# A change to a kernel

A Trainium2 kernel in raw Bass for eight cores. Each change is traced through the code before it is run; then its result is given, and at the end why.

## The inputs

The reference program's inputs, by name, type and shape, before any split over the cores:

~~~text
L0_attn_x: float32 [4, 2048, 2048]
L0_attn_Wq: float32 [2048, 1024]
L0_attn_Wk: float32 [2048, 1024]
L0_attn_Wkg1: float32 [2048, 16]
L0_attn_Wkg2: float32 [16, 1024]
L0_attn_bkg2: float32 [1024]
L0_attn_Wv: float32 [2048, 2048]
L0_attn_Wg: float32 [2048, 2048]
L0_attn_bg: float32 [2048]
L0_attn_Wo: float32 [2048, 2048]
L0_ffn_w_gate: float32 [8192, 2048]
L0_ffn_w_up: float32 [8192, 2048]
L0_ffn_w_down: float32 [2048, 8192]
~~~

## The kernel

This version passes the check below. Parts that the changes do not touch are left out, as marked.

~~~python
import contextlib
import numpy as np
import concourse.bass as bass
import concourse.mybir as mybir
from concourse.bass_utils import run_bass_kernel_spmd
F32 = mybir.dt.float32
BF16 = mybir.dt.bfloat16
FP16 = mybir.dt.float16
FP8 = mybir.dt.float8e4
I8T = mybir.dt.int8
AF = mybir.ActivationFunctionType
OP = mybir.AluOpType
AX = mybir.AxisListType
D = 2048
H = 8
DV = 256
CH = 128
TOK = 1024
NCH = TOK // CH
# ... lines 20 to 31 left out
    return np.ascontiguousarray(h, np.float32)
def tile_cols(w, m=128):
    di, no = w.shape
    t = w.reshape(di // 128, 128, no // m, m).transpose(2, 1, 0, 3)
    return np.ascontiguousarray(t.reshape(no // m * 128, di // 128 * m))
HS = 0.125
# ... lines 38 to 44 stand in the diff
    def __call__(self, instr, sem=None):
        sem = self.sem if sem is None else sem
        self.n[sem.name] = self.n.get(sem.name, 0) + 1
        self.last = (sem, self.n[sem.name])
        instr.then_inc(sem, 1)
        return self.last
# ... lines 51 to 66 left out
STEPS_GU = gate_up_order()
# ... lines 68 to 83 left out
        self.i, self.slot, self.what, self.step = i, i % RING, what, step
# ... lines 85 to 91 left out
def entry_table():
# ... lines 93 to 119 left out
    for eng in SUMS_ATT:
        add_sum(eng, (0, 1, 2))
    pe, dma, nd, sd = 0.0, 0.0, 0, None
    for s, (kind, oc, grps) in enumerate(STEPS_GU):
# ... lines 124 to 129 left out
        while n < len(grps) and s >= NS - 2:
# ... lines 131 to 133 left out
            elif sums_left["d"] and not sums_left["u"] and dma + JOB <= pe:
# ... lines 135 to 137 left out
            elif sd and not sums_left["d"] and s > sd + 3 and dma + JOB + COPY <= pe:
# ... lines 139 to 165 left out
ENTS, ENT_AT, JOBS = entry_table()
SUMS, FJOBS = JOBS[:len(SUMS_ATT)], JOBS[len(SUMS_ATT):]
def sums_done(kind, eng):
    return max([j.count for j in JOBS if j.entry is None and j.eng == eng and
# ... lines 170 to 259 left out
    return (u // 4, u % 4) if u < 8 else (2 + u % 2, (u - 8) // 2)
RU, B4, n_ru, n_b4 = {}, {}, 0, 0
for d in range(5):
    for c in range(NCH):
        us = [("v", d, c)] + ([("s", d, 0), ("s", d, 1)] if c == 1 else []) if d < 4 else []
        for u in us + ([("g", d - 1, c)] if d else []):
# ... lines 266 to 273 stand in the diff
    B4[("o", h, vh)] = n_b4
    n_b4 += 1
def pj(g, j):
    return 15 - j if g else j
def build():
    nc = bass.Bass("TRN2", target_bir_lowering=False)
    din = lambda name, shape: nc.dram_tensor(name, shape, F32, kind="ExternalInput").ap()
# ... lines 281 to 283 left out
    wk = din("wk", [2 * 128, 16 * 512])
# ... lines 285 to 295 left out
    c_f = din("c_f", [128, 272])
# ... lines 297 to 301 left out
    RA = lambda name, shape, dt: top.enter_context(nc.sbuf_tensor(name, shape, dt))
    SEM = lambda name: top.enter_context(nc.semaphore(name))
    hi_t = RA("hi_t", [128, 384], FP16)
    cf_t = RA("cf_t", [128, 272], F32)
# ... lines 306 to 313 left out
    rstdo = RA("rstdo", [128, 2 * NCH], F32)
# ... lines 315 to 326 left out
    idf_t, ones_t, bg_c = cf_t[:, 0:128], cf_t[:, 128:256], cf_t[:, 256:272]
# ... lines 328 to 332 left out
    KB = 1024
    O_X, O_R, O_P0, O_K, O_Q0, O_Q1 = 0, 32 * KB, 64 * KB, 96 * KB, 128 * KB, 144 * KB
    O_W, O_M = 160 * KB, 184 * KB
    assert BASE + O_M + 20 * KB <= nc.sbuf_usable_end
    def AT(name, shape, dt, off):
        return nc.alloc_sbuf_tensor_at(name, shape, dt, offset=BASE + off)
    P2 = [AT("P2_0", [128, 64, 512], FP16, O_P0), AT("P2_1", [128, 64, 512], FP16, O_X)]
    x_res = AT("x_res", [128, NCH, D], BF16, O_X)
    xq = [AT(f"xq{g}", [128, 16, 512], BF16, (O_Q0, O_Q1)[g]) for g in range(2)]
    wfb = [AT(f"wfb{i}", [128, D], F32, off) for i, off in enumerate(
        [O_W + 8 * KB * i for i in range(3)] + [O_X + 8 * KB * i for i in range(4)] + [O_M + 8 * KB])]
    tq = [AT(f"tq{i}", [128, 16, 128], FP8, O_M + 2 * KB * ((i - 2) % RING + (4 if i < 2 else 0)))
          for i in range(RING)]
    sig_scr = [AT(f"sig_scr{i}", [128, 512], FP16, O_M + (8 + i) * KB) for i in range(4)]
    bc_g = [AT(f"bc_g{i}", [128, 512], F32, O_M + (12 + 2 * i) * KB) for i in range(2)]
    wk_t = AT("wk_t", [128, 16, 1024], BF16, O_X)
    xT = AT("xT", [128, 16, 1024], BF16, O_R)
    Z = AT("Z", [128, H, 16, 128], BF16, O_P0)
    UL = AT("UL", [128, 256], FP16, O_P0)
    xh_pre = AT("xh_pre", [128, NCH, D], BF16, O_K)
    kp = AT("kp", [128, NCH, 1024], BF16, O_Q0)
    bk_tmp = AT("bk_tmp", [65, 1024], F32, O_Q0)
# ... lines 355 to 361 stand in the diff
    wkg1_t = AT("wkg1_t", [128, 16, 16], BF16, O_M + 18 * KB + 512)
    im_t = AT("im_t", [128, 256], BF16, O_M + 19 * KB)
    dl = AT("dl", [128, H * NCH], F32, O_M + 19 * KB + 512)
    bso = AT("bso", [128, 2 * NCH, 6], F32, O_M + 18 * KB)
    mvo = AT("mvo", [128, 2 * NCH, 2], F32, O_M + 18 * KB + 512)
    idb_t, mask_t = im_t[:, 0:128], im_t[:, 128:256]
    kq = AT("kq", [128, H, NCH, 2, CH], BF16, O_K)
    o_h = AT("o_h", [128, H, NCH, DV], FP16, O_K)
    wq_s = [AT(f"wq_s{i}", [128, 16, 128], BF16, O_Q0 + 4 * KB * i) for i in range(4)]
    gkln = AT("gkln", [128, 1024], FP16, O_Q1)
    gkc = AT("gkc", [128, NCH, CH], F32, O_Q1 + 2 * KB)
    e1 = AT("e1", [128, 1024], BF16, O_Q1 + 6 * KB)
    e3 = AT("e3", [128, 1024], BF16, O_Q1 + 8 * KB)
    rmask = AT("rmask", [128, NCH, CH], FP16, O_Q1 + 10 * KB)
    wv_s = [AT(f"wv_s{i}", [128, 16, 2 * DV], BF16, off)
            for i, off in enumerate((O_X, O_Q0 + 4 * KB, O_P0, O_X))]
    wg_s = [AT(f"wg_s{i}", [128, 16, DV], BF16, O_X + 16 * KB + 8 * KB * i) for i in range(2)]
    P_T = [AT(f"P_T{g}", [128, 16, 512], BF16, (O_Q0, O_Q1)[g]) for g in range(2)]
    v_p = AT("v_p", [128, NCH, 2 * DV], BF16, O_M)
    ketm = AT("ketm", [128, 2, 2, 2, CH], BF16, O_M + 8 * KB)
    amT = AT("amT", [128, 2, 2, 2, CH], BF16, O_M + 10 * KB)
    T_s = [AT(f"T_s{i}", [128, 2, DV], F32, O_M + (12 + 2 * i) * KB) for i in range(2)]
    S_b = [AT(f"S_b{i}", [128, 2, DV], BF16, O_M + (16 + i) * KB) for i in range(2)]
    wo_s = [AT(f"wo_s{b}", [128, 16, 512], BF16, O_P0 + 16 * KB * b) for b in (1, 0, 2, 3)]
    a_t = [AT(f"a_t{c}", [128, D], FP16, O_M + 4 * KB * c) for c in range(CPG)]
    ps = [top.enter_context(nc.psum_tensor(f"ps{i}", [128, 512], F32)) for i in range(8)]
    psb = [t[:].bitcast(BF16) for t in ps]
    psh = [t[:].bitcast(FP16) for t in ps]
# ... lines 390 to 392 left out
    SLOTS = [xT_q + xh, xT_q + xh] + [
        [quad(P2[g], q) for q in range(16)] + [quad(xq[g], q).bitcast(FP16) for q in range(4)]
        for g in range(2)]
    XQ_DST = [[quad(xq[g], q) for q in range(4)] for g in range(2)] + [
        [SLOTS[2 + g][XF[2 + g].idx[q]].bitcast(BF16) for q in range(16)] for g in range(2)]
    y_t = [[SLOTS[2 + g][XF[2 + g].free[c]] for c in range(CPG)] for g in range(2)]
    late = [SLOTS[2][XF[2].idx[q]] for q in range(16)]
    x1_t = [[late[g * 4 + c].bitcast(BF16) for c in range(CPG)] for g in range(2)]
    out_t = [[late[8 + 2 * c + h].bitcast(F32) for h in range(2)] for c in range(CPG)]
# ... lines 402 to 414 stand in the diff
    s_wq = [SEM(f"wq_loaded{i}") for i in range(4)]
    s_qm, s_qe, s_ked = SEM("q_mm"), SEM("q_decayed"), SEM("k_decayed")
    s_wv, s_wg = [SEM(f"wv_loaded{i}") for i in range(4)], [SEM(f"wg_loaded{i}") for i in range(2)]
    s_rm, s_re = SEM("proj_mm"), SEM("proj_evacuated")
    s_sig2 = SEM("gate_sigmoid")
    s_b4, s_b4e = SEM("bank4_mm"), SEM("bank4_copied")
    s_am, s_amk = SEM("a_mm"), SEM("a_masked")
    s_kv, s_tu, s_sb = SEM("kv_mm"), SEM("state_updated"), SEM("state_bf")
# ... lines 423 to 428 left out
    s_wab, s_wav = SEM("weight_abs"), SEM("weight_abs_vector")
# ... lines 430 to 467 left out
            return tern_d[i * 128:(i + 1) * 128, :]
        r = 2 * i + "gu".index(kind)
        return tern_gu[r * 128:(r + 1) * 128, :]
    def int8_tile(x, i):
        buf = SLOTS[x.n][x.A[i % 4 // 2]].bitcast(I8T)
# ... lines 473 to 478 stand in the diff
        c = x_chunk(n)
        return t1p[n % 2][0:16, :] if n < 8 else t1o[0:16, c * 128:(c + 1) * 128]
    def tensor_program(t):
        t.wait_ge(s_cst[0], 16 * 5)
        t.wait_ge(s_set, 2)
        def x_transposes(n):
            t.wait_ge(s_lx, n + 1)
            for half in range(2):
                u = 2 * n + half
                if u >= 2:
                    t.wait_ge(s_xte, u - 1)
                for i in range(8):
                    j = half * 8 + i
                    mm = t.transpose(out=psb[4 + half][:, i * 128:(i + 1) * 128],
                                     in_=xhat_dst(n)[:, j * 128:(j + 1) * 128], identity=idb_t)
                mm.then_inc(s_xtp, 1)
        def gate1(n):
            c = x_chunk(n)
            t.wait_ge(s_xte, 2 * n + 2)
            if n >= 1:
                t.wait_ge(s_t1c, n)
            for j in range(16):
                mm = t.matmul(out=ps[7][0:16, 0:128], lhsT=wkg1_t[:, j, :],
                              rhs=xT[:, j, c * 128:(c + 1) * 128], start=(j == 0), stop=(j == 15))
            mm.then_inc(s_t1m, 1)
# ... lines 504 to 511 left out
        def suffix(n, half):
            w = 2 * n + half
            t.wait_ge(s_gk, w + 1)
            t.matmul(out=ps[2 + half][:, 0:512], lhsT=UL[:, 0:128],
                     rhs=gk[n % 2][:, half * 512:(half + 1) * 512], start=(n == 0), stop=True,
                     skip_group_check=True).then_inc(s_um, 1)
        def suffix_rest(n, half):
            w = 2 * n + half
            t.wait_ge(s_dec, w + 1)
            t.matmul(out=ps[2 + half][:, 0:512], lhsT=UL[:, 128:256],
# ... lines 522 to 567 stand in the diff
                t.wait_ge(s_t1c, 16)
            else:
                t.wait_ge(s_gkl, h)
            for half in range(2):
                mm = t.matmul(out=ps[4 + half][:, 0:512], lhsT=wkg2_t[:, h * 128:(h + 1) * 128],
# ... lines 573 to 575 left out
        for m in range(16):
            h, half = m // 2, m % 2
            t.wait_ge(s_ke, m - 3) if m >= 4 else t.wait_ge(s_ze, 29 + m)
            for j in range(16):
                mm = t.matmul(out=ps[m % 4][:, 0:512], lhsT=wk_t[:, j, h * 128:(h + 1) * 128],
# ... lines 581 to 597 left out
        def bank_free(r):
            if r >= 3:
                t.wait_ge(s_re, r - 2)
            elif r == 0:
# ... lines 602 to 632 left out
        def block(e, r):
            n, b = 4 * e + r, B4[("k", e, r)]
            t.wait_ge(s_ked, 2 * e + 2)
            if n == 0:
                t.wait_ge(s_gkl, H)
            t.wait_ge(s_b4e, b)
# ... lines 639 to 645 left out
                for hh in range(2):
                    mm = t.matmul(out=ps[3][:, (2 * i + hh) * 128:(2 * i + hh + 1) * 128],
                                  lhsT=kq[:, 2 * e + hh, 2 * r + i, 0, :],
                                  rhs=kq[:, 2 * e + hh, 2 * r + i, 1, :], start=True, stop=True)
            mm.then_inc(s_am, 1)
# ... lines 651 to 659 stand in the diff
            n, r = 8 * e + c, 4 * e + c // 2
            t.wait_ge(s_re, RU[("v", e, c)] + 1)
            if c < 7:
                if 7 * e + c >= 1:
                    t.wait_ge(s_tu, 2 * (7 * e + c))
                t.wait_ge(s_b4e, B4[("k", e, c // 2)] + 1)
# ... lines 666 to 682 left out
        for d in range(5):
            e, f = d - 1, d - 2
            for c in range(NCH):
                if e >= 0 and not (d == 4 and c == 7):
                    chunk(e, c)
                if d < 4:
                    values(d, c)
                    if c == 1:
                        state0(d, 0)
# ... lines 692 to 701 stand in the diff
                    gates(e, c)
        def wo_part(G, u, js):
            cb, ci = wo_order(G, u)
            for j in js:
                mm = t.matmul(out=ps[u % 4][:, 0:512],
# ... lines 707 to 713 left out
            t.wait_ge(s_we, 16 * G + u - 3)
            wo_part(G, u, range(16))
        t.wait_ge(s_re, n_ru)
        t.wait_ge(s_amk, 16)
        t.wait_ge(s_b4e, B4[("o", 5, 1)] + 1)
# ... lines 719 to 724 stand in the diff
        t.wait_ge(s_b4e, n_b4)
        for ci in range(CPG):
            wo_part(0, ci, range(12, 16))
        def weight_sums(n):
            t.wait_ge(s_sr, n + 1)
            t.wait_ge(s_oe, 4 * NCH) if n == 0 else t.wait_ge(s_bcc, 4 if n == 1 or DOWN_FIRST else 5)
            t.matmul(out=ps[7][:, 0:1], lhsT=ones_t, rhs=sred[:, 0:1], start=True,
                     stop=True).then_inc(s_sm, 1)
        bank16 = psh[4:7]
        max16, bank7 = psh[7], ps[7]
        def prep_transposes(x, c):
            t.wait_ge(s_xh, x.n * CPG + c + 1)
            if x.n == 0 and c == 0:
                t.wait_ge(s_b4e, n_b4)
                t.wait_ge(s_tu, 7 * H)
                t.wait_ge(s_oe, 4 * NCH)
# ... lines 741 to 836 left out
        for step in range(WO0 + 4, 0):
            beside(step)
            wo_unit(step >= WO1, step - (WO1 if step >= WO1 else WO0))
        for step in range(NSTEP):
# ... lines 841 to 845 left out
    def vector_program(v):
        own = Own(v, own_v)
# ... lines 848 to 852 left out
        def x_stats(n):
            v.wait_ge(s_xin[n % 2], 16 * (n // 2 + 1))
            if n >= 1:
                own.wait()
            for i in range(4):
                own(v.bn_stats(out=bst[:, 0, 6 * i:6 * i + 6],
                               in_=xin[n % 2][:, i * 512:(i + 1) * 512]))
            own.wait()
            if n >= 2:
                v.wait_ge(s_lx, n - 1)
            own(v.bn_aggr(out=mvx[:, n % 2, :], in_=bst[:, 0, :]), s_lv)
        def x_norm(n):
            v.wait_ge(s_lr, n + 1)
            if n >= 10:
                v.wait_ge(s_xtp, 2 * (n - 1))
            v.tensor_scalar(out=xhat_dst(n), in0=xin[n % 2][:], scalar1=mvx[:, n % 2, 0:1],
                            scalar2=rstdx[:, n % 2:n % 2 + 1], op0=OP.subtract,
                            op1=OP.mult).then_inc(s_lx, 1)
        def t1_copy(n):
            v.wait_ge(s_t1m, n + 1)
            if 2 <= n < 8:
                v.wait_ge(s_zm, 2 * (n - 1))
# ... lines 875 to 884 stand in the diff
                job_loaded(v, j)
                own(v.tensor_reduce(out=scol[:, j.col:j.col + 1], in_=wfb[j.slot][:], axis=AX.X,
                                    op=OP.add, apply_absolute_value=True), s_wav)
        x_stats(0)
        x_norm(0)
        v.wait_ge(s_cst[0], 16 * 5)
# ... lines 891 to 915 stand in the diff
        own(v.memset(rmask[:, :, 0:1], 0.0))
        own.wait()
        def decay_scan(h):
            v.wait_ge(s_gkl, h + 1)
            if h >= 1:
                v.wait_ge(s_e, h)
            v.tensor_tensor_scan(out=gkc[:].rearrange("p c f -> p (c f)"),
                                 data0=rmask[:].rearrange("p c f -> p (c f)"), data1=gkln[:],
                                 initial=0.0, op0=OP.mult, op1=OP.add).then_inc(s_sc, 1)
        decay_scan(0)
        for h in range(H):
# ... lines 927 to 929 left out
            for half in range(2):
                m = 2 * h + half
                v.wait_ge(s_qm, m + 1)
                v.tensor_tensor(out=kq[:, h, 4 * half:4 * half + 4, 1, :],
# ... lines 934 to 936 left out
                                op=OP.mult).then_inc(s_qe, 1)
            v.wait_ge(s_ke, 2 * h + 2)
            v.tensor_tensor(out=kq[:, h, :, 0, :], in0=kq[:, h, :, 0, :],
                            in1=e3[:].rearrange("p (c f) -> p c f", c=NCH),
                            op=OP.mult).then_inc(s_ked, 1)
# ... lines 942 to 951 left out
        def gates(e, n):
            r, h, oc, half = RU[("g", e, n)], 2 * e + n // 4, n // 2 % 2, n % 2
            dst = P_T[half][:, pj(half, 2 * h + oc), :]
            v.wait_ge(s_sig2, 8 * e + n + 1)
            v.scalar_tensor_tensor(out=dst, in0=ps[r % 3][:, 0:512],
                                   scalar=bg_c[:, 2 * h + oc:2 * h + oc + 1], in1=dst, op0=OP.add,
                                   op1=OP.mult).then_inc(s_re, 1)
        def block(e, r):
            n = 4 * e + r
            v.wait_ge(s_b4, B4[("k", e, r)] + 1)
            v.tensor_copy(out=ketm[:, n % 2].rearrange("p c h f -> p (c h f)"),
                          in_=psb[4][:, 0:512]).then_inc(s_b4e, 1)
            v.wait_ge(s_am, n + 1)
            v.tensor_tensor(out=amT[:, n % 2].rearrange("p c h f -> p (c h) f"),
                            in0=ps[3][:, 0:512].rearrange("p (c f) -> p c f", c=4),
                            in1=mask_t[:, None, :].to_broadcast([128, 4, CH]),
                            op=OP.mult).then_inc(s_amk, 1)
        def state_bf(e, c):
# ... lines 970 to 974 left out
            for hh in range(2):
                own.need(tok_T.get((e % 2, hh)))
                src, dst, col = T_s[e % 2][:, hh, :], S_b[n % 2][:, hh, :], 8 * (2 * e + hh) + c - 1
                if c == 0:
                    i = v.tensor_copy(out=dst, in_=src)
                else:
                    i = v.tensor_scalar(out=dst, in0=src, scalar1=dl[:, col:col + 1], scalar2=None,
                                        op0=OP.mult, op1=OP.bypass)
                tok_S[e % 2, hh] = own(i, s_sb)
        def state(e, c):
            v.wait_ge(s_kv, 7 * e + c + 1)
            for hh in range(2):
# ... lines 987 to 990 left out
                else:
                    i = v.scalar_tensor_tensor(out=T, in0=T, scalar=dl[:, col:col + 1], in1=kv,
                                               op0=OP.mult, op1=OP.add)
                tok_T[e % 2, hh] = own(i, s_tu)
        def o_stats(e, c):
            v.wait_ge(s_oe, 8 * e + c + 1)
            for hh in range(2):
                own(v.bn_stats(out=bso[:, 2 * c + hh, :], in_=o_h[:, 2 * e + hh, c, :]))
        def o_aggr(e):
            own.wait()
            if e >= 1:
# ... lines 1002 to 1010 stand in the diff
                own(i, s_on if n == 2 * NCH - 1 else None)
        def gate_o(h, vh):
            v.wait_ge(s_b4, B4[("o", h, vh)] + 1)
# ... lines 1014 to 1020 stand in the diff
            for c in range(NCH):
                if e >= 0 and c < 7:
                    state(e, c)
                    state_bf(e, c + 1)
                if d < 4:
                    values(d, c)
                    if c == 1:
                        state0(d, 0)
# ... lines 1029 to 1038 stand in the diff
                    o_stats(f, 7)
                    o_aggr(f)
                if e >= 0:
# ... lines 1042 to 1052 stand in the diff
        def wo_stats(G, u):
            cb, ci = wo_order(G, u)
            v.wait_ge(s_we, 16 * G + u + 1)
            a = a_t[ci % 2 if G else ci]
            own(v.bn_stats(out=bstw[:, ci, 6 * cb:6 * cb + 6], in_=a[:, cb * 512:(cb + 1) * 512]))
            if cb == 3:
                own.wait()
                own(v.bn_aggr(out=mvw[:, ci, :], in_=bstw[:, ci, :]), s_av)
        def x1_sum(G, ci):
            a = a_t[ci % 2 if G else ci]
            v.wait_ge(s_ar, 4 * G + ci + 1)
            tok = own(v.tensor_scalar(out=a[:], in0=a[:], scalar1=mvw[:, ci, 0:1],
                                      scalar2=rstdw[:, ci:ci + 1], op0=OP.subtract, op1=OP.mult))
# ... lines 1066 to 1076 left out
        def weight_scales(n):
            col = slice(n, n + 1)
            v.wait_ge(s_sm, n + 1)
            own(v.tensor_scalar(out=s_col[:, col], in0=ps[7][:, 0:1], scalar1=1.0 / (D * I8),
                                scalar2=EPS, op0=OP.mult, op1=OP.max))
            own.wait()
            own(v.tensor_scalar(out=s127[:, col], in0=s_col[:, col], scalar1=1.0 / 127.0,
                                scalar2=None, op0=OP.mult, op1=OP.bypass))
            own(v.reciprocal(out=is_col[:, col], in_=s_col[:, col]), s_sc2)
        weight_sums(0)
        bank7, max16 = ps[7], psh[7]
        written = [{} for _ in XF]
        scaled = [None] * len(XF)
        def clamp(e):
            v.wait_ge(s_wsc, e.job.count)
            wait_slot(v, e)
            if e.i == 2:
                v.wait_ge(s_x1, NCH)
# ... lines 1095 to 1103 left out
        def xhat(x, c):
# ... lines 1105 to 1107 left out
            v.tensor_scalar(out=xh[c], in0=x_res[:, x.n * CPG + c, :], scalar1=mv[:, c, 0:1],
                            scalar2=rstd[:, c:c + 1], op0=OP.subtract,
                            op1=OP.mult).then_inc(s_xh, 1)
# ... lines 1111 to 1135 left out
        def diag(x, i, col):
            d = SLOTS[x.n][x.M if i else x.spare].bitcast(F32)[:, 512:1024]
            own.wait()
            for c in range(CPG):
                own(v.tensor_scalar(out=d[:, c * 128:(c + 1) * 128], in0=idf_t,
                                    scalar1=col[:, c:c + 1], scalar2=None, op0=OP.mult,
                                    op1=OP.bypass), s_dg if c == CPG - 1 else None)
        def columns(x):
# ... lines 1144 to 1148 left out
            if x.n < 2:
                own(v.tensor_scalar(out=am1[g][:], in0=amx[:], scalar1=CW2 / HS, scalar2=EPS,
                                    op0=OP.mult, op1=OP.max))
# ... lines 1152 to 1154 left out
                own(v.tensor_scalar(out=kcol[:], in0=kcol[:], scalar1=127.0 * CW2 / HS, scalar2=None,
                                    op0=OP.mult, op1=OP.bypass))
                diag(x, 0, kcol)
                own(v.tensor_scalar(out=gcol[:], in0=am1[g][:], scalar1=s127[:, 0:1], scalar2=None,
                                    op0=OP.mult, op1=OP.bypass))
                diag(x, 1, gcol)
            else:
                own(v.tensor_tensor(out=amx[:], in0=amx[:], in1=am1[g][:], op=OP.mult))
                own.wait()
                own(v.tensor_scalar(out=gcol[:], in0=amx[:], scalar1=CW8 / HS, scalar2=EPS,
                                    op0=OP.mult, op1=OP.max))
# ... lines 1166 to 1168 left out
                own(v.tensor_tensor(out=kcol[:], in0=kcol[:], in1=am1[g][:], op=OP.mult))
                own.wait()
                own(v.tensor_scalar(out=kcol[:], in0=kcol[:], scalar1=127.0 * CW8 / HS, scalar2=None,
                                    op0=OP.mult, op1=OP.bypass))
                diag(x, 0, kcol)
                own(v.tensor_scalar(out=deq8[g][:], in0=gcol[:], scalar1=s127[:, 2:3], scalar2=None,
                                    op0=OP.mult, op1=OP.bypass))
        def bcast_copy(x, i):
            v.wait_ge(s_bc, x.b_bc + i + 1)
            dst = bc_g[x.n][:] if i else SLOTS[x.n][x.spare].bitcast(F32)[:, 0:512]
            tok = own(v.tensor_copy(out=dst, in_=bank7[:, 0:512]), s_bcc)
            if i == 0:
                scaled[x.n] = tok
        def quantise(x, i):
# ... lines 1183 to 1187 left out
            v.tensor_tensor(out=int8_tile(x, i).rearrange("p (j f) -> p j f", j=4),
                            in0=S[x.idx[i]].rearrange("p (j f) -> p j f", j=4),
                            in1=k.unsqueeze(1).to_broadcast([128, 4, 512]),
                            op=OP.mult).then_inc(s_q8, 1)
# ... lines 1192 to 1200 left out
        def final_sum(g, c):
            v.wait_ge(s_fr, g + 1)
            tok = own(v.tensor_scalar(out=y_t[g][c], in0=y_t[g][c], scalar1=mv[:, c, 0:1],
                                      scalar2=rstd[:, c:c + 1], op0=OP.subtract, op1=OP.mult))
# ... lines 1205 to 1240 left out
        def silu(keep):
            while len(pending) > keep:
# ... lines 1243 to 1245 left out
                silu_at[0] = own(v.tensor_tensor(out=P, in0=P, in1=sig_scr[n % 4][:], op=OP.mult), s_sg)
        silu_at, n_gate = [None], [0]
        def gate_up(step):
            kind, oc, _ = STEPS_GU[step]
            if step == FIRST_C:
                v.wait_ge(s_x1s, 16)
                for slot in range(3, 7):
                    wait_job(v, [j for j in JOBS if j.slot == slot][-1])
            if step in (FIRST_UP, NGU - 1):
                silu(0)
            for k, g in UNITS[step]:
                P = P2[g][:, oc, :]
                v.wait_ge(s_gu, k + 1)
                if kind == "g":
                    tok = own(v.tensor_tensor(out=P, in0=ps[k % 4][:, 0:512], in1=bc_g[g][:],
                                              op=OP.mult), s_gue)
# ... lines 1262 to 1264 left out
                else:
                    own.need(silu_at[0])
                    own(v.scalar_tensor_tensor(out=P, in0=ps[k % 4][:, 0:512], scalar=s127[:, 1:2],
                                               in1=P, op0=OP.mult, op1=OP.mult), s_gue)
        for step in range(WO0, 0):
# ... lines 1270 to 1275 left out
            wo_stats(int(step >= WO1), step - (WO1 if step >= WO1 else WO0))
        for step in range(NSTEP):
# ... lines 1278 to 1297 left out
    def scalar_program(s):
        own = Own(s, own_a)
        s.wait_ge(s_set, 1)
        sums = iter([j for j in SUMS if j.eng == "a"])
        def weight_abs(j):
            job_loaded(s, j)
            w = wfb[j.slot][:]
            s.activation(out=w, in_=w, func=AF.Abs,
                         accum_out=scol[:, j.col:j.col + 1]).then_inc(s_wab, 1)
        def sum_some(n):
            for _, j in zip(range(n), sums):
                weight_abs(j)
        def x_rstd(n):
            s.wait_ge(s_lv, n + 1)
            if n >= 2:
                s.wait_ge(s_lx, n - 1)
            own(s.activation(out=rstdx[:, n % 2:n % 2 + 1], in_=mvx[:, n % 2, 1:2], func=AF.Ln,
                             bias=EPS))
            own.wait()
            own(s.activation(out=rstdx[:, n % 2:n % 2 + 1], in_=rstdx[:, n % 2:n % 2 + 1],
                             func=AF.Exp, scale=-0.5), s_lr)
        def x_transposed(n):
            c = x_chunk(n)
# ... lines 1321 to 1327 stand in the diff
        def gate_ln(n, half):
            w = 2 * n + half
            s.wait_ge(s_zm, w + 1)
            own(s.activation(out=ps[6][:, 0:512], in_=ps[6][:, 0:512], func=AF.Exp, scale=-1.0))
            own.wait()
            if n >= 2:
                s.wait_ge(s_lm, 2 * (n - 1))
            s.activation(out=gk[n % 2][:, half * 512:(half + 1) * 512], in_=ps[6][:, 0:512],
                         func=AF.Ln, bias=1.0).then_inc(s_gk, 1)
# ... lines 1337 to 1374 stand in the diff
            if h == 0:
                s.wait_ge(s_lx, 16)
            else:
                s.wait_ge(s_sc, h)
            for half in range(2):
                own(s.activation(out=ps[4 + half][:, 0:512], in_=ps[4 + half][:, 0:512],
                                 func=AF.Exp, scale=-1.0))
# ... lines 1382 to 1386 left out
        def decays(h):
# ... lines 1388 to 1391 left out
            own(s.activation(out=e1[:], in_=flat, func=AF.Exp, scale=-1.0 / 16.0))
            own(s.activation(out=e3[:], in_=flat, func=AF.Exp, scale=1.0 / 16.0, bias=-LN16))
            s.activation(out=dl[:, 8 * h:8 * h + 8], in_=gkc[:, :, CH - 1], func=AF.Exp,
                         scale=-1.0 / 16.0).then_inc(s_e, 1)
        for m in range(16):
            h, half = m // 2, m % 2
            s.wait_ge(s_km, m + 1)
            s.activation(out=kq[:, h, 4 * half:4 * half + 4, 0, :],
                         in_=ps[m % 4][:, 0:512].rearrange("p (c f) -> p c f", c=4),
                         func=AF.Copy).then_inc(s_ke, 1)
# ... lines 1402 to 1404 left out
            elif m % 2 and m > 1:
                sum_some(1)
        for h in range(H):
            if h < 7:
                gate_own(h + 1)
            sum_some(1)
            if h < 7:
                decays(h + 1)
        def o_copy(e, c):
            n = 8 * e + c
            s.wait_ge(s_om, n + 1)
            s.activation(out=o_h[:, 2 * e:2 * e + 2, c, :],
                         in_=ps[6 + n % 2][:, 0:512].rearrange("p (h f) -> p h f", h=2),
                         func=AF.Copy).then_inc(s_oe, 1)
        def gate_sig(e, n):
            r, h, oc, half = RU[("g", e, n)], 2 * e + n // 4, n // 2 % 2, n % 2
            s.wait_ge(s_rm, r + 1)
            if e == 0 and n == 0:
                s.wait_ge(s_ked, H)
# ... lines 1424 to 1426 left out
        def o_rstd(e):
# ... lines 1428 to 1430 left out
            own(s.activation(out=rstdo[:], in_=rstdo[:], func=AF.Exp, scale=-0.5), s_or)
        for d in range(5):
            e, f = d - 1, d - 2
            for c in range(NCH):
                if e >= 0 and not (d == 4 and c == 7):
                    o_copy(e, c)
                if f >= 0 and c == 1:
                    o_rstd(f)
                if d == 4 and c == 6:
# ... lines 1440 to 1446 stand in the diff
            s.wait_ge(s_wm, 16 * G + u + 1)
            if G and cb == 0:
                s.wait_ge(s_x1, (1, 2, CPG + 1, CPG + 2)[ci])
            s.activation(out=a_t[ci % 2 if G else ci][:, cb * 512:(cb + 1) * 512],
                         in_=ps[u % 4][:, 0:512], func=AF.Copy).then_inc(s_we, 1)
            if cb == 3:
                wo_rstd(4 * G + ci)
        def wo_rstd(n):
# ... lines 1455 to 1458 left out
            own(s.activation(out=rstdw[:, col], in_=rstdw[:, col], func=AF.Exp, scale=-0.5), s_ar)
        bank16 = psh[4:7]
        def scale(j):
# ... lines 1462 to 1465 left out
            s.activation(out=w.bitcast(I8T)[:, 0:D], in_=w, func=AF.Copy,
                         scale=is_col[:, m:m + 1]).then_inc(s_wsc, 1)
        def inv_std(sem):
            own(s.activation(out=rstd[:], in_=mv[:, :, 1], func=AF.Ln, bias=EPS))
            own.wait()
            own(s.activation(out=rstd[:], in_=rstd[:], func=AF.Exp, scale=-0.5), sem)
        def prep_rstd(x, c):
# ... lines 1473 to 1477 left out
            own(s.activation(out=rstd[:, c:c + 1], in_=rstd[:, c:c + 1], func=AF.Exp, scale=-0.5), s_pr)
        def transposed(x, c):
            for half in range(2):
                u = x.n * 24 + 2 * c + half
                s.wait_ge(s_hb, u + 1)
                s.activation(out=P2[1][:, 48 + half * 8:56 + half * 8, c * 128:(c + 1) * 128],
                             in_=bank16[u % 3].rearrange("p (j f) -> p j f", j=8),
                             func=AF.Copy).then_inc(s_hbe, 1)
        def hadamard_out(x, q):
            for jo in range(4):
                u = x.b_hb + 4 * q + jo
                s.wait_ge(s_hb, u + 1)
                s.activation(out=SLOTS[x.n][x.out[q]][:, jo * 512:(jo + 1) * 512],
                             in_=ps[4 + u % 3][:, 0:512], func=AF.Copy).then_inc(s_hbe, 1)
# ... lines 1492 to 1497 left out
        def widen(x, i):
            s.wait_ge(s_q8, x.b_q + i + 1)
            s.activation(out=XQ_DST[x.n][i], in_=int8_tile(x, i), func=AF.Copy).then_inc(s_xq, 1)
# ... lines 1501 to 1516 left out
                    if x.t_qc[i] == step:
                        widen(x, i)
        for step in range(WO0, 0):
            if step == -7:
                for j in jobs_of_step(-1):
# ... lines 1522 to 1528 stand in the diff
        for step in range(NSTEP):
            for j in jobs_of_step(step):
                scale(j) if j.entry else weight_abs(j)
            beside_first(step)
            if step < NGU:
# ... lines 1534 to 1541 left out
            else:
                d = step - NGU
                g, cb = d // 64, d // 16 % 4
                if d % 16 == 15:
                    for tok in range(CPG):
                        s.wait_ge(s_dnb, d // 16 * 4 + tok + 1)
                        s.activation(out=y_t[g][tok][:, cb * 512:(cb + 1) * 512],
                                     in_=ps[tok][:, 0:512], func=AF.Copy,
# ... lines 1550 to 1555 left out
        inv_std(s_fr)
    def gpsimd_program(p):
        p.dma_start(out=im_t[:], in_=c_bf).then_inc(s_cst[0], 16)
        p.dma_start(out=hi_t[:], in_=c_hf[:, 0:384]).then_inc(s_cst[0], 16)
        p.dma_start(out=wkg1_t[:], in_=wkg1.rearrange("p (j c) -> p j c", j=16)
# ... lines 1561 to 1571 stand in the diff
            p.dma_start(out=wq_s[h % 4][:], in_=wq[h * 128:(h + 1) * 128, :].rearrange(
                "p (j c) -> p j c", j=16)).then_inc(s_wq[h % 4], 16)
        def load_wv(d):
            p.dma_start(out=wv_s[d][:], in_=wv[d * 128:(d + 1) * 128, :].rearrange(
                "p (j c) -> p j c", j=16)).then_inc(s_wv[d], 16)
# ... lines 1577 to 1595 left out
        p.wait_ge(s_ked, H)
# ... lines 1597 to 1621 left out
        p.wait_ge(s_x1, NCH)
# ... lines 1623 to 1644 left out
    def sync_program(y):
        def load_x(n):
            c = x_chunk(n)
            if n >= 2:
                y.wait_ge(s_lx, n - 1)
            src = x_pre if n < 8 else x_own
            y.dma_start(out=xin[n % 2][:], in_=src[c * 128:(c + 1) * 128, :]
                        ).then_inc(s_xin[n % 2], 16)
        src = {"g": wgt, "u": wut, "d": wdt}
        seen = set()
        def load_job(j):
            if j.prev:
                wait_job(y, j.prev)
            if j.slot not in seen and 3 <= j.slot < 7:
                y.wait_ge(s_x1s, 16)
                y.wait_ge(s_xh, 8)
            if j.slot not in seen and j.slot == 7:
                y.wait_ge(s_gue, NUNIT)
                y.wait_ge(s_sg, 2 * 64)
            seen.add(j.slot)
# ... lines 1665 to 1685 stand in the diff
        for e in ENTS:
            if e.of is not None:
                wait_slot(y, e)
                y.wait_ge(s_st[e.of.slot], 16 * e.of.nstore)
                y.dma_start(out=tq[e.slot][:].rearrange("p j c -> p (j c)"), in_=copy_of(e.what)
                            ).then_inc(s_tl[e.slot], 16)
            while njob < len(JOBS) and JOBS[njob].pos <= e.i:
                load_job(JOBS[njob])
                njob += 1
# ... lines 1695 to 1703 left out
def stage_shared(inp):
# ... lines 1705 to 1708 left out
    after = (jj > ii).astype(np.float32)
# ... lines 1710 to 1714 left out
    return dict(
        wq=tile_cols(f(inp["L0_attn_Wq"])),
        wk=tile_cols(f(inp["L0_attn_Wk"]), 512),
# ... lines 1718 to 1731 left out
        c_f=np.concatenate([eye, np.ones((128, 128), np.float32),
# ... lines 1733 to 1750 left out
        seq, half = c // 2, c % 2
# ... lines 1752 to 1758 left out
        seq, half = c // 2, c % 2
        out[seq, half * TOK:(half + 1) * TOK, :] = res.results[c]["y"]
    return out
~~~

## The check

Each version is built for the chip and then run in the instruction-level simulator with its race detector on. The run must end, and the outputs must be finite and agree with the reference within bounds. A version can fail by a data race, a semaphore race, a deadlock, NaN or inf, wrong values, a read of memory that it has not written, or a refusal by the build. The simulator fills memory that was never written with NaN and refuses most reads of bytes that still belong to an earlier tile.

## Change 1, to the kernel above

~~~diff
--- before.py
+++ after.py
@@ -38,7 +38,7 @@
 WO0, WO1 = -32, -16
 NS = 32
 RING = 6
-SUMS_ATT = "av" * 8 + "vav" * 8 + "a" * 56
+SUMS_ATT = "av" * 5 + "vav" * 6 + "a" * (6 + 8 + 40 + 6)
 class Own:
     def __init__(self, h, sem):
         self.h, self.sem, self.n, self.last, self.met = h, sem, {}, None, {}
@@ -266,8 +266,8 @@
             RU[u] = n_ru
             n_ru += 1
         bs = [("k", d - 1, c // 2 + 1)] if d and c in (0, 2, 4) else []
-        bs += [("o", 2 * (d - 2) + (c - 2) // 2, c % 2)] if d >= 2 and 2 <= c <= 5 else []
-        for b in bs + ([("k", d, 0)] if d < 4 and c == 6 else []):
+        bs += [("k", d, 0)] if d < 4 and c == 6 else []
+        for b in bs + ([("o", 2 * (d - 2) + (c - 4) // 2, c % 2)] if d >= 2 and c >= 4 else []):
             B4[b] = n_b4
             n_b4 += 1
 for h, vh in ((6, 0), (6, 1), (7, 0), (7, 1)):
@@ -355,7 +355,8 @@
     xin = [AT(f"xin{i}", [128, D], F32, O_Q1 + 8 * KB * i) for i in range(2)]
     xho = [AT(f"xho{i}", [128, D], BF16, O_M + 4 * KB * i) for i in range(2)]
     gk = [AT(f"gk{i}", [128, 1024], FP16, O_M + (8 + 2 * i) * KB) for i in range(2)]
-    dec = [AT(f"dec{i}", [128, 512], BF16, O_M + (12 + i) * KB) for i in range(2)]
+    dec = [AT(f"dec{i}", [128, 512], BF16, O_P0 + (1 + i) * KB) for i in range(6)]
+    wk_f = [AT(f"wk_f{i}", [128, 4, 512], F32, O_P0 + 8 * KB * (i + 1)) for i in range(3)]
     t1o = AT("t1o", [65, 1024], BF16, O_M + 14 * KB)
     wkg2_t = AT("wkg2_t", [65, 1024], BF16, O_M + 16 * KB)
     t1p = [AT(f"t1p{i}", [65, 128], BF16, O_M + 18 * KB + 256 * i) for i in range(2)]
@@ -402,13 +403,13 @@
     own_v, own_a = SEM("own_vector"), SEM("own_scalar")
     s_cst, s_set = [SEM(f"consts{i}") for i in range(2)], SEM("setup_vector")
     s_xin = [SEM(f"x_loaded{i}") for i in range(2)]
-    s_wk = [SEM(f"wk_loaded{i}") for i in range(2)]
+    s_wkf, s_wk = [SEM(f"wk_loaded{i}") for i in range(3)], [SEM(f"wk_cast{i}") for i in range(2)]
     s_lv, s_lr, s_lx = SEM("ln_var"), SEM("ln_rstd"), SEM("ln_done")
     s_xtp, s_xte = SEM("x_transposed"), SEM("x_transposed_copied")
     s_t1m, s_t1c = SEM("t1_mm"), SEM("t1_copied")
     s_zm, s_gk = SEM("gk_mm"), SEM("gk_ready")
     s_um, s_dec, s_lm = SEM("suffix_mm"), SEM("decay_ready"), SEM("suffix_added")
-    s_kp, s_kpe = SEM("kpre_mm"), SEM("kpre_ready")
+    s_kp, s_kpe = [SEM(f"kpre_mm{i}") for i in range(2)], [SEM(f"kpre_ready{i}") for i in range(2)]
     s_zz, s_ze = SEM("state_xk_mm"), SEM("state_xk_copied")
     s_km, s_ke = SEM("k_mm"), SEM("k_copied")
     s_zo, s_gkl, s_sc, s_e = SEM("gk_own_mm"), SEM("gk_own_ln"), SEM("gk_scanned"), SEM("decays_ready")
@@ -473,6 +474,12 @@
         return buf[:, i % 2 * D:(i % 2 + 1) * D]
     def x_chunk(n):
         return 7 - n % 8
+    def dec_of(n, half):
+        return dec[2 + n % 4 if half else n % 2]
+    def cast_wk(op, h, i):
+        h.wait_ge(s_wkf[i % 3], 16 * (i // 3 + 1))
+        op(out=wk_t[:, i % 4 * 4:i % 4 * 4 + 4, i // 4 * 512:i // 4 * 512 + 512], in_=wk_f[i % 3][:]
+           ).then_inc(s_wk[i % 2], 1)
     def xhat_dst(n):
         return xh_pre[:, x_chunk(n), :] if n < 8 else xho[n % 2][:]
     def t1_dst(n):
@@ -522,46 +529,60 @@
                      rhs=gk[n % 2][:, half * 512:(half + 1) * 512], start=False, stop=True,
                      skip_group_check=True).then_inc(s_lm, 1)
         def k_prefix(n, half):
-            w, c = 2 * n + half, x_chunk(n)
+            c = x_chunk(n)
             if n == 0:
-                t.wait_ge(s_wk[half], 16 * 4)
-            if w >= 2:
-                t.wait_ge(s_kpe, w - 1)
+                t.wait_ge(s_wk[0], 2 * half + 2)
+                t.wait_ge(s_wk[1], 2 * half + 2)
+            if n >= 1:
+                t.wait_ge(s_kpe[half], n)
             for j in range(16):
                 mm = t.matmul(out=ps[half][:, 0:512], lhsT=xT[:, j, c * 128:(c + 1) * 128],
                               rhs=wk_t[:, j, half * 512:(half + 1) * 512], start=(j == 0),
                               stop=(j == 15))
-            mm.then_inc(s_kp, 1)
+            mm.then_inc(s_kp[half], 1)
         x_transposes(0)
         gate1(0)
+        x_transposes(1)
         gate2(0, 0)
+        gate1(1)
         gate2(0, 1)
+        suffix(0, 0)
+        suffix(0, 1)
         for n in range(8):
-            x_transposes(n + 1)
-            for half in range(2):
-                suffix(n, half)
-            k_prefix(n, 0)
-            gate1(n + 1)
-            k_prefix(n, 1)
+            x_transposes(n + 2)
             if n < 7:
                 gate2(n + 1, 0)
-                for half in range(2):
-                    suffix_rest(n, half)
+            k_prefix(n, 0)
+            if n < 7:
+                suffix_rest(n, 0)
+                suffix_rest(n, 1)
                 gate2(n + 1, 1)
-        t.wait_ge(s_kpe, 16)
+            gate1(n + 2)
+            if n >= 3:
+                k_prefix(n - 3, 1)
+            if n < 7:
+                suffix(n + 1, 0)
+                suffix(n + 1, 1)
+        for n in range(5, 8):
+            k_prefix(n, 1)
+        t.wait_ge(s_kpe[0], 8)
         t.wait_ge(s_dec, 16)
         for q in range(32):
             half, j = q // 16, q % 16
+            if q == 16:
+                t.wait_ge(s_kpe[1], 8)
             if q >= 4:
                 t.wait_ge(s_ze, q - 3)
+            elif q == 1:
+                t.wait_ge(s_kpe[1], 8)
             for c in range(NCH):
                 mm = t.matmul(out=ps[q % 4][:, 0:512], lhsT=xh_pre[:, c, j * 128:(j + 1) * 128],
                               rhs=kp[:, c, half * 512:(half + 1) * 512], start=(c == 0),
                               stop=(c == NCH - 1))
             mm.then_inc(s_zz, 1)
-            if q % 4 == 1 and q // 4 < 7:
-                x_transposes(9 + q // 4)
-            if q % 4 == 3 and q // 4 < 7:
+            if q % 4 == 1 and q // 4 < 6:
+                x_transposes(10 + q // 4)
+            if q % 4 == 0 and 1 <= q // 4 < 7:
                 gate1(9 + q // 4)
         def gate_own(h):
             if h == 0:
@@ -651,9 +672,9 @@
         def o_transposes(h, vh):
             b = B4[("o", h, vh)]
             t.wait_ge(s_on, h // 2 + 1)
-            t.wait_ge(s_b4e, b)
+            t.wait_ge(s_b4e, b - (h == 6 and vh == 1 or h == 7))
             for c in range(NCH):
-                mm = t.transpose(out=psh[4][:, c * 128:(c + 1) * 128],
+                mm = t.transpose(out=psh[4 + (h >= 6 and vh)][:, c * 128:(c + 1) * 128],
                                  in_=o_h[:, h, c, vh * 128:(vh + 1) * 128], identity=idh_t)
             mm.then_inc(s_b4, 1)
         def chunk(e, c):
@@ -692,10 +713,10 @@
                         state0(d, 1)
                 if e >= 0 and c in (0, 2, 4):
                     block(e, c // 2 + 1)
-                if f >= 0 and 2 <= c <= 5:
-                    o_transposes(2 * f + (c - 2) // 2, c % 2)
                 if d < 4 and c == 6:
                     block(d, 0)
+                if f >= 0 and c >= 4:
+                    o_transposes(2 * f + (c - 4) // 2, c % 2)
                 if e >= 0:
                     if d == 4 and c == 6:
                         chunk(e, 7)
@@ -719,6 +740,7 @@
         t.wait_ge(s_wo[0], 16)
         for ci in range(CPG):
             wo_part(0, ci, range(12))
+        t.wait_ge(s_tu, 7 * H)
         for h in (6, 7):
             o_transposes(h, 0)
             o_transposes(h, 1)
@@ -875,10 +897,10 @@
             v.tensor_copy(out=t1_dst(n), in_=ps[7][0:16, 0:128]).then_inc(s_t1c, 1)
         def k_decay(n, half):
             w, c = 2 * n + half, x_chunk(n)
-            v.wait_ge(s_kp, w + 1)
+            v.wait_ge(s_kp[half], n + 1)
             v.wait_ge(s_dec, w + 1)
             v.tensor_tensor(out=kp[:, c, half * 512:(half + 1) * 512], in0=ps[half][:, 0:512],
-                            in1=dec[half][:], op=OP.mult).then_inc(s_kpe, 1)
+                            in1=dec_of(n, half)[:], op=OP.mult).then_inc(s_kpe[half], 1)
         sums = iter([j for j in SUMS if j.eng == "v"])
         def weight_abs(n):
             for _, j in zip(range(n), sums):
@@ -891,25 +913,35 @@
         v.wait_ge(s_cst[1], 16 * 2)
         v.tensor_tensor(out=wkg2_t[64:65, :], in0=bk_tmp[64:65, :], in1=wkg2_t[64:65, :],
                         op=OP.subtract).then_inc(s_set, 1)
+        cast_wk(v.tensor_copy, v, 0)
         x_stats(1)
         t1_copy(0)
         x_norm(1)
+        cast_wk(v.tensor_copy, v, 2)
         x_stats(2)
+        t1_copy(1)
+        x_norm(2)
+        x_stats(3)
         for n in range(8):
-            x_norm(n + 2)
-            x_stats(n + 3)
-            t1_copy(n + 1)
+            x_norm(n + 3)
+            x_stats(n + 4)
             k_decay(n, 0)
-            k_decay(n, 1)
-            weight_abs(1)
-        for i in range(7):
-            if i + 10 < 16:
-                x_norm(i + 10)
+            t1_copy(n + 2)
+            if n >= 3:
+                k_decay(n - 3, 1)
+                weight_abs(1)
+            elif n < 2:
+                cast_wk(v.tensor_copy, v, 4 + 2 * n)
+        k_decay(5, 1)
+        k_decay(6, 1)
+        k_decay(7, 1)
+        for i in range(6):
             if i + 11 < 16:
-                x_stats(i + 11)
-            t1_copy(9 + i)
+                x_norm(i + 11)
+            if i + 12 < 16:
+                x_stats(i + 12)
+            t1_copy(10 + i)
             weight_abs(2)
-        weight_abs(2)
         v.wait_ge(s_lx, 16)
         own(v.memset(rmask[:], 1.0))
         own.wait()
@@ -1002,9 +1034,9 @@
                 v.wait_ge(s_on, e)
             for n in range(2 * NCH):
                 own(v.bn_aggr(out=mvo[:, n, :], in_=bso[:, n, :]), s_ov if n == 2 * NCH - 1 else None)
-        def o_norm(e):
+        def o_norm(e, part):
             v.wait_ge(s_or, e + 1)
-            for n in range(2 * NCH):
+            for n in range(NCH * part, NCH * part + NCH):
                 o = o_h[:, 2 * e + n % 2, n // 2, :]
                 i = v.tensor_scalar(out=o, in0=o, scalar1=mvo[:, n, 0:1],
                                     scalar2=rstdo[:, n:n + 1], op0=OP.subtract, op1=OP.mult)
@@ -1014,7 +1046,7 @@
             v.wait_ge(s_re, RU[("g", h // 2, 7)] + 1)
             for g in range(2):
                 dst = P_T[g][:, pj(g, 2 * h + vh), :]
-                own(v.tensor_tensor(out=dst, in0=psh[4][:, g * 512:(g + 1) * 512], in1=dst,
+                own(v.tensor_tensor(out=dst, in0=psh[4 + (h >= 6 and vh)][:, g * 512:(g + 1) * 512], in1=dst,
                                     op=OP.mult), s_b4e if g else None)
         for d in range(5):
             e, f = d - 1, d - 2
@@ -1029,10 +1061,10 @@
                         state0(d, 1)
                 if e >= 0 and c in (0, 2, 4):
                     block(e, c // 2 + 1)
-                if f >= 0 and 2 <= c <= 5:
-                    gate_o(2 * f + (c - 2) // 2, c % 2)
                 if d < 4 and c == 6:
                     block(d, 0)
+                if f >= 0 and c >= 4:
+                    gate_o(2 * f + (c - 4) // 2, c % 2)
                 if d < 4 and c == 7:
                     state_bf(d, 0)
                 if f >= 0 and c == 0:
@@ -1042,11 +1074,12 @@
                     gates(e, c)
                     if c >= 1:
                         o_stats(e, c - 1)
-                if f >= 0 and c == 1:
-                    o_norm(f)
+                if f >= 0 and c in (1, 2):
+                    o_norm(f, c - 1)
         o_stats(3, 7)
         o_aggr(3)
-        o_norm(3)
+        o_norm(3, 0)
+        o_norm(3, 1)
         for h in (6, 7):
             gate_o(h, 0)
             gate_o(h, 1)
@@ -1321,7 +1354,7 @@
             for half in range(2):
                 s.wait_ge(s_xtp, 2 * n + half + 1)
                 if n >= 8:
-                    s.wait_ge(s_kp, 2 * (n - 7))
+                    s.wait_ge(s_kp[1], n - 7)
                 s.activation(out=xT[:, half * 8:half * 8 + 8, c * 128:(c + 1) * 128],
                              in_=psb[4 + half].rearrange("p (j f) -> p j f", j=8),
                              func=AF.Copy).then_inc(s_xte, 1)
@@ -1337,38 +1370,54 @@
         def decay(n, half):
             w = 2 * n + half
             s.wait_ge(s_um, w + 1)
-            if n >= 1:
-                s.wait_ge(s_kpe, w - 1)
-            s.activation(out=dec[half][:], in_=ps[2 + half][:, 0:512], func=AF.Exp,
+            if half and n >= 4:
+                s.wait_ge(s_kpe[1], n - 3)
+            elif half == 0 and n >= 2:
+                s.wait_ge(s_kpe[0], n - 1)
+            s.activation(out=dec_of(n, half)[:], in_=ps[2 + half][:, 0:512], func=AF.Exp,
                          scale=-1.0 / 16.0, bias=-LN16).then_inc(s_dec, 1)
         own(s.activation(out=rstdx[:, 0:1], in_=cst_t[:, 1:2], func=AF.Ln, bias=EPS))
         own.wait()
+        def cast(out, in_):
+            return s.activation(out=out, in_=in_, func=AF.Copy)
         x_rstd(0)
+        cast_wk(cast, s, 1)
+        x_transposed(0)
         x_rstd(1)
-        x_transposed(0)
+        cast_wk(cast, s, 3)
+        x_transposed(1)
         gate_ln(0, 0)
         gate_ln(0, 1)
         x_rstd(2)
+        decay(0, 0)
+        decay(0, 1)
+        x_rstd(3)
         for n in range(8):
-            x_transposed(n + 1)
-            decay(n, 0)
-            decay(n, 1)
-            x_rstd(n + 3)
-            sum_some(1)
+            x_transposed(n + 2)
             if n < 7:
                 gate_ln(n + 1, 0)
+            x_rstd(n + 4)
+            if n < 2:
+                cast_wk(cast, s, 5 + 2 * n)
+            elif n >= 3:
+                sum_some(1)
+            if n < 7:
                 gate_ln(n + 1, 1)
+                decay(n + 1, 0)
+                decay(n + 1, 1)
         for q in range(32):
             half, j = q // 16, q % 16
-            if q % 4 == 1 and q // 4 < 5:
-                x_rstd(11 + q // 4)
+            if q % 4 == 1 and q // 4 < 4:
+                x_rstd(12 + q // 4)
             s.wait_ge(s_zz, q + 1)
+            if q == 0:
+                s.wait_ge(s_kpe[1], 8)
             s.activation(out=Z[:, 4 * half:4 * half + 4, j, :],
                          in_=ps[q % 4][:, 0:512].rearrange("p (h f) -> p h f", h=4),
                          func=AF.Copy).then_inc(s_ze, 1)
-            if q % 4 == 1 and q // 4 < 7:
-                x_transposed(9 + q // 4)
-            if q % 4 == 3:
+            if q % 4 == 1 and q // 4 < 6:
+                x_transposed(10 + q // 4)
+            if q % 4 == 3 and q // 4 < 6:
                 sum_some(1)
         def gate_own(h):
             s.wait_ge(s_zo, h + 1)
@@ -1440,7 +1489,7 @@
                     o_copy(e, 7)
                 if e >= 0:
                     gate_sig(e, c)
-                sum_some(c not in (3, 7) if 0 < d < 4 else c % 2 == 0)
+                sum_some((1, 2, 1, 1, 1, 2, 1, 0)[c] if 0 < d < 4 else 1 if d == 0 else c < 5)
         o_rstd(3)
         def wo_copy(G, u):
             cb, ci = wo_order(G, u)
@@ -1522,7 +1571,7 @@
                     scale(j)
             beside_first(step)
             wo_copy(int(step >= WO1), step - (WO1 if step >= WO1 else WO0))
-            if step < WO1:
+            if step < WO1 - 4 and step % 2:
                 sum_some(1)
             beside_last(step)
         n_gate = 0
@@ -1561,11 +1610,6 @@
                     ).then_inc(s_cst[0], 16)
         p.dma_start(out=UL[:], in_=c_hf[:, 384:640]).then_inc(s_cst[0], 16)
         p.dma_start(out=wkg2_t[:], in_=wkg2).then_inc(s_cst[0], 16)
-        for half in range(2):
-            for q in range(4):
-                p.dma_start(out=wk_t[:, 4 * q:4 * q + 4, half * 512:(half + 1) * 512],
-                            in_=wk[half * 128:(half + 1) * 128, q * 2048:(q + 1) * 2048].rearrange(
-                                "p (j n) -> p j n", j=4)).then_inc(s_wk[half], 16)
         def load_wq(h):
             if h >= 4:
                 p.wait_ge(s_qm, 2 * (h - 4) + 2)
@@ -1665,21 +1709,38 @@
             kind, i = j.what
             y.dma_start(out=wfb[j.slot][:], in_=src[kind][i * 128:(i + 1) * 128, :]
                         ).then_inc(s_wfl[j.slot], 16)
+        def load_wk(i):
+            if i >= 3:
+                y.wait_ge(s_wk[(i - 3) % 2], (i - 3) // 2 + 1)
+            y.dma_start(out=wk_f[i % 3][:], in_=wk[i // 4 * 128:i // 4 * 128 + 128,
+                                                  i % 4 * 2048:i % 4 * 2048 + 2048].rearrange(
+                "p (j n) -> p j n", j=4)).then_inc(s_wkf[i % 3], 16)
         load_x(0)
         y.dma_start(out=bk_tmp[64:65, :], in_=bkg2).then_inc(s_cst[1], 16)
+        y.dma_start(out=cf_t[:], in_=c_f).then_inc(s_cst[1], 16)
+        load_wk(0)
+        load_wk(1)
         load_x(1)
-        y.dma_start(out=cf_t[:], in_=c_f).then_inc(s_cst[1], 16)
+        load_wk(2)
         load_x(2)
+        load_wk(3)
         load_x(3)
+        for i in range(4, 7):
+            load_wk(i)
         njob = 0
-        for n in range(12):
-            if n < 8:
-                load_x(n + 4)
-            for _ in range(2 if n < 8 else 3):
+        for n in range(8):
+            load_x(n + 4)
+            if n == 0:
+                load_wk(7)
+            for _ in range(2 if n >= 3 else 0):
                 load_job(JOBS[njob])
                 njob += 1
-            if n >= 8:
-                load_x(n + 4)
+        for n in range(12, 16):
+            load_job(JOBS[njob])
+            load_job(JOBS[njob + 1])
+            load_job(JOBS[njob + 2])
+            njob += 3
+            load_x(n)
         while njob < len(SUMS):
             load_job(JOBS[njob])
             njob += 1
~~~

### Trace

**Step 1. Hunks in order.**
- `SUMS_ATT`: order and number of the weight sums.
- `B4`: bank-4 order; "o" units move from c 2..5 to c 4..7, after `("k", d, 0)`.
- `dec`: six 1 KB tiles at O_P0+1..7 KB. `wk_f`: three 8 KB F32 tiles at O_P0+8..32 KB.
- `s_wkf`, `s_wk`, `s_kp`, `s_kpe`: become or stay lists with new meanings.
- New `dec_of` and `cast_wk`.
- Tensor: first phase re-pipelined, half 1 of `k_prefix` delayed by three.
- `o_transposes`: banks 4 and 5 for h 6, 7; new `s_tu` wait.
- Vector: casts, `k_decay`, statistics order, sums, `o_norm` in two parts, `gate_o` order and bank.
- Scalar: casts, decay waits, order, sum counts.
- GpSimd: wk load removed. Sync: `load_wk` and new load order.

**Step 2. Do the new tiles collide in space?** `UL` takes 512 B at O_P0, `dec` O_P0+1 KB to 7 KB, `wk_f` 8 KB to 32 KB, exactly where `xh_pre` at O_K begins. `Z` covers all 32 KB. Its first write is scalar q=0, after `s_zz` 1 and `s_kpe[1]` 8. `s_zz` 1 follows the PE's waits on `s_kpe[0]` 8, `s_dec` 16 and all the casts, and the last `UL` matmul. Every older reader under `Z` is finished.

**Step 3. wk path.** Casts 0,2,4,6 are on Vector (`s_wk[0]`), 1,3,5,7 on Scalar (`s_wk[1]`). `k_prefix(0,0)` waits 2 and 2, hence casts 0..3, which are the columns of half 0. `k_prefix(0,1)` waits 4 and 4. `load_wk(3)` overwrites `wk_f[0]` after `s_wk[0]`≥1 (cast 0); `load_wk(4)` waits `s_wk[1]`≥1 (cast 1); `load_wk(7)` waits `s_wk[0]`≥3 (cast 4). Each `s_wkf` has one load in flight, since the reload follows the cast that waited for the full 16. The DMA is F32 to F32 from Sync, so it needs no cast; the DMA page of the Trainium skill ties casting DMAs to GpSimd, and here the engines cast instead. Source slices [128,2048] match [128,4,512].

**Step 4. Does the start deadlock?** Sync: x0, constants, wk0, wk1, x1, wk2, x2 (`s_lx`≥1), wk3 (cast 0), x3 (`s_lx`≥2), wk4..6 (casts 1,2,3), x4 (`s_lx`≥3), wk7 (cast 4), x5. Scalar cast 3 follows `x_rstd(1)`, so `x_norm(1)` is not held by it, and wk3 needs only cast 0 and x2's issue. `x_transposed(1)` needs `x_norm(1)`, available. PE runs `x_transposes(1)`, `gate2(0,0)`, `gate1(1)`, `gate2(0,1)`; scalar `gate_ln(0,0)` comes after `x_transposed(1)`, whose transposes are already issued. No cycle. Vector `t1_copy(1)` then `x_norm(2)` needs `x_rstd(2)`, which needs `gate2(0,1)`; that does not need `x_norm(2)`.

**Step 5. Trip n=0.** PE: transposes(2), gate2(1,0), k_prefix(0,0), rests after `s_dec` 1 and 2, gate2(1,1), gate1(2), suffix(1). Scalar: transposed(2), gate_ln(1,0), x_rstd(4), cast 5, gate_ln(1,1), decay(1). x_rstd(4) needs `x_stats(4)`, before `k_decay(0,0)` on Vector. x4's load needs casts 1..3, done. Vector cast 4 then releases wk7 before x5 is needed at n=1. Closed.

**Step 6. Middle trip, n=3.** Vector: x_norm(6), x_stats(7), k_decay(3,0) (`s_dec` 7, from scalar's previous trip), t1_copy(5), k_decay(0,1). PE issues gate1(5), then k_prefix(0,1), then suffix(4). Scalar decay(4,1) rewrites `dec[2]` and waits `s_kpe[1]`≥1, which is k_decay(0,1), met without suffix(4). Half 0: decay(4,0) rewrites `dec[0]`, waits `s_kpe[0]`≥3, k_decay(2,0). For n=7, decay(7,1) waits 4, k_decay(3,1), on Vector at n=6; its matmul at PE n=6 follows gate1(8), which needs `s_xte` 18, already given at scalar n=6's top.

**Step 7. Is xT overwritten early?** `x_transposed(8)` waits `s_kp[1]`≥1: k_prefix(0,1) follows k_prefix(0,0) on the PE, and the tensor page says matmuls complete in order. `x_transposed(15)` waits 8. x_transposes(8) is issued at PE n=6, after k_prefix(0,1) at n=3. `x_norm(10)` needs `s_xtp` 18, also from n=6.

**Step 8. State-product banks.** q=0 writes bank 0 after `s_kpe[0]` 8. q=1 waits `s_kpe[1]` 8 before bank 1. Banks 2 and 3 are covered by `s_dec` 16. q≥16 reads half 1 of `kp`, after the same wait. PE transposes 10..15 at q=1..21, gate1 10..15 at q=4..24; x_rstd 12..15, x_norm 11..15, t1_copy 10..15: each index appears once.

**Step 9. Sum jobs against loads.** Vector: 5+12=17 against 5+12 "v". Scalar early: 5+6. Sync n=3 loads jobs 0,1; n=4 2,3; on to 8,9 at n=7. With three slots job 5 waits job 2 (scalar n=4), job 7 waits 4 (n=5). Later, jobs 10..12 precede x12 and wait 7,8,9, all within n≤7. Jobs 13..15 precede x13 and wait 10,11,12; 11 runs at scalar q=3, before x_rstd(13) at q=5. Jobs 16..18 wait 14, scalar q=7, before x_rstd(14) at q=9. The slot rotation is in left-out lines; three is taken from `(0, 1, 2)`.

**Step 10. Does 60 match?** The passing 56 equals m-part+8+26+16, so the m-part is 6. New: 6, 8, attention 8+27+5=40, and odd steps -31..-21, six. 60. The list falls from 96 to 88; the remainder goes to `entry_table`, whose lines are left out, with `sums_left` visible as its bookkeeping.

**Step 11. B4 order.** At c=4: k(d-1,3), then o. At c=6: k(d,0), then o. PE and Vector emit in that order. `chunk(e,6)` needs k(e,3), copied at c=4. `o_norm` parts cover n 0..7 and 8..15, `s_on` at 15, at c=1 and c=2, before the o work at c=4. `o_aggr` rewrites `mvo` only in the next d, after `s_on`.

**Step 12. Final four transposes.** With base B: (6,0) waits B, bank 4; (6,1) waits B, bank 5; (7,0) waits B+1, so gate_o(6,0) is finished with bank 4; (7,1) waits B+2, gate_o(6,1) finished with bank 5. The earlier reader of bank 5 appears to be `state`, whose lines are partly left out; `s_tu` 7·8=56 is its whole count (4·7·2). The preparation's use of banks 4..6 waits `s_b4e` n_b4. Vector reading one bank while the PE writes the other is no collision by the PSUM page.

**Step 13. Weighing.** No fault followed. The riskiest new access is the `Z` write over `dec`, closed by `s.wait_ge(s_kpe[1], 8)` at q=0; next is bank 5, closed by `t.wait_ge(s_tu, 7 * H)`. Residual doubt lies in the left-out job table and in left-out users of the renamed semaphores. The forecast is a pass.

Verdict before the run: it passes the check (chance of passing: 85 in 100).

### Result

The version passed the check. It also gave the right result on a Trainium2 chip.

## Why change 1 passed

A near version deadlocked:

~~~text
DeadlockException: Deadlock detected!
simulate(): machine quiescent with 5 timeline(s) still parked — deadlock:
  Core 0: SP waits for DVE, DVE waits for SP.
  Core 0: SP is stuck at I-19039 (EventSemaphore, just before kernel.py:1715): wk_cast0 (Sem110) is 2 and must be >= 3. DVE I-12332 (TensorCopy, kernel.py:481) would add 1, but comes 16 instructions after I-12316, where DVE is stuck; 1 more instruction would add to it.
  Core 0: DVE is stuck at I-12316 (EventSemaphore, just before kernel.py:880): x_loaded0 (Sem105) is 32 and must be >= 48. SP I-19042 (DMACopy, kernel.py:1695) would add 16, but comes 3 instructions after I-19039, where SP is stuck; 5 more instructions would add to it.
[cut]
~~~

From that version to this one:

~~~diff
--- before.py
+++ after.py
@@ -356,5 +356,5 @@
     xho = [AT(f"xho{i}", [128, D], BF16, O_M + 4 * KB * i) for i in range(2)]
     gk = [AT(f"gk{i}", [128, 1024], FP16, O_M + (8 + 2 * i) * KB) for i in range(2)]
-    dec = [AT(f"dec{i}", [128, 512], BF16, O_P0 + (1 + i) * KB) for i in range(5)]
+    dec = [AT(f"dec{i}", [128, 512], BF16, O_P0 + (1 + i) * KB) for i in range(6)]
     wk_f = [AT(f"wk_f{i}", [128, 4, 512], F32, O_P0 + 8 * KB * (i + 1)) for i in range(3)]
     t1o = AT("t1o", [65, 1024], BF16, O_M + 14 * KB)
@@ -476,5 +476,5 @@
         return 7 - n % 8
     def dec_of(n, half):
-        return dec[2 + n % 3 if half else n % 2]
+        return dec[2 + n % 4 if half else n % 2]
     def cast_wk(op, h, i):
         h.wait_ge(s_wkf[i % 3], 16 * (i // 3 + 1))
@@ -1371,6 +1371,6 @@
             w = 2 * n + half
             s.wait_ge(s_um, w + 1)
-            if half and n >= 3:
-                s.wait_ge(s_kpe[1], n - 2)
+            if half and n >= 4:
+                s.wait_ge(s_kpe[1], n - 3)
             elif half == 0 and n >= 2:
                 s.wait_ge(s_kpe[0], n - 1)
@@ -1726,9 +1726,11 @@
         load_wk(3)
         load_x(3)
-        for i in range(4, 8):
+        for i in range(4, 7):
             load_wk(i)
         njob = 0
         for n in range(8):
             load_x(n + 4)
+            if n == 0:
+                load_wk(7)
             for _ in range(2 if n >= 3 else 0):
                 load_job(JOBS[njob])
~~~

The tightest place is Sync's issue order around `load_wk(7)`. It refills `wk_f[1]` and waits `s_wk[0]`≥3. The third increment is cast 4, on Vector in trip n=0 behind `x_stats(4)`. That call needs x4, `s_xin[0]`≥48. Here `load_x(n + 4)` issues x4 first, and `if n == 0:` places `load_wk(7)` after it.

The near version ran `for i in range(4, 8):` before any `load_x(4)`. The message shows this cycle: SP has `wk_cast0` at 2 and needs 3, while Vector has `x_loaded0` at 32 and needs 48. The code and the message together decide the case.

The other three hunks remove a second cycle, seen in the code but not run alone. With five tiles, `decay(3,1)` waits `s_kpe[1]`≥1, which is `k_decay(0,1)`. On Vector that follows `t1_copy(5)`, which needs `gate1(5)`. On the PE, `gate1(5)` stands behind `suffix_rest(3,1)`, which waits `s_dec` 8, the increment of `decay(3,1)` itself. `dec[2 + n % 4 if half else n % 2]` with `if half and n >= 4:` moves the first such wait to `decay(4,1)`. `gate1(5)` does not need that one.

The trace in hindsight. The forecast was right. Step 5 decided it: x4 is issued before wk7, and cast 4 then releases wk7. Step 4 has the same Sync order. Step 6 takes the right trip for the `dec` ring and finds `decay(4,1)` free, but it does not name `suffix_rest(3,1)`, whose `s_dec` 8 makes the fourth half-1 tile necessary.

The recount agrees on 17 Vector sums, 11 early Scalar sums, 60 in the last term, 96 falling to 88, and `s_tu` 56.

Step 9's slot rotation, step 10's remainder and step 12's earlier reader of bank 5 rested on left-out lines. The pass settles them for the simulator, and the chip run gave the right result.

To carry over. When loads that wait for casts are added to an in-order queue that also feeds the casting engine, trace what that engine must receive before each awaited cast. For a buffer ring with delayed consumers, follow the first reuse wait through every engine, including later matmuls that need the stalled write.
